# A change to a kernel

A Trainium2 kernel in Tile for eight cores. Each change is traced through the code before it is run; then its result is given, and at the end why.

## The inputs

From the reference program:

~~~python
kernel_name = 'mk_xattn_seq_d1_seqx_r4_661fa9'
~~~

The reference program's inputs, by name, type and shape, before any split over the cores:

~~~text
x: bfloat16 [32, 256, 256]
ctx_768: bfloat16 [32, 256, 192]
L0_xattn_Wq1: bfloat16 [256, 1024]
L0_xattn_Wk1: bfloat16 [256, 1024]
L0_xattn_Wv1: bfloat16 [256, 1024]
L0_xattn_Wo1: bfloat16 [1024, 256]
L0_xattn_bo1: bfloat16 [256]
L0_xattn_Wq2: bfloat16 [256, 1024]
L0_xattn_Wk2: bfloat16 [192, 1024]
L0_xattn_Wv2: bfloat16 [192, 1024]
L0_xattn_Wo2: bfloat16 [1024, 256]
L0_xattn_bo2: bfloat16 [256]
L0_xattn_Wp: bfloat16 [256, 2048]
L0_xattn_bp: bfloat16 [2048]
L0_xattn_W2: bfloat16 [1024, 256]
L0_xattn_b2: bfloat16 [256]
L0_xattn_g1: bfloat16 [256]
L0_xattn_be1: bfloat16 [256]
L0_xattn_g2: bfloat16 [256]
L0_xattn_be2: bfloat16 [256]
L0_xattn_g3: bfloat16 [256]
L0_xattn_be3: bfloat16 [256]
~~~

## The kernel

This version passes the check below.

~~~python
import concourse.bass as bass
from concourse import mybir
from concourse.libnrt import PhysicalAddress, get_dma_mask_from_physical, logical_to_physical_core_id
from concourse.masks import make_identity
ACT = mybir.ActivationFunctionType
ALU = mybir.AluOpType
F32 = mybir.dt.float32
BF = mybir.dt.bfloat16
NB = 4
H = 16
EPS = 1e-5
P = "L0_xattn_"
GROUPS = ((0, 1, 2), (3, 4, 5), (6, 7))
def input_shard_spec():
    c = ("core_a", "core_b", "hbm")
    return {"x": (c, None, None), "ctx_768": (c, None, None)}
def kernel(tc, ins, outs):
    nc = tc.nc
    out = outs[0]
    pe, act, dve, pool, sp = nc.tensor, nc.scalar, nc.vector, nc.gpsimd, nc.sync
    with (
        tc.sbuf_pool(name="const", bufs=1) as cp,
        tc.sbuf_pool(name="work", bufs=2) as wp,
        tc.sbuf_pool(name="att", bufs=2) as ap_,
    ):
        psum = {}
        with tc.block(name="main", schedule_with_timeline_sim=True):
            everyone = [list(range(8))]
            every = cp.tile([128, 8, NB, 512], BF, name="every")
            counts = cp.tile([128, 8], F32, name="counts")
            x_sb = cp.tile([128, NB, 2, 256], BF, name="x_sb")
            c_sb = cp.tile([128, NB, 2, 384], BF, name="c_sb")
            mine = x_sb
            def xload(b):
                sp.dma_start(out=x_sb[:, b], in_=ins["x"][b].rearrange("(t p) d -> p t d", p=128))
            def cload(b, eng=sp):
                eng.dma_start(out=c_sb[:, b, :, 0:192], in_=ins["ctx_768"][b].rearrange("(t p) d -> p t d", p=128))
            def cdup(b, eng):
                eng.tensor_copy(c_sb[:, b, :, 192:384], c_sb[:, b, :, 0:192])
            def wload(name, eng, kp=128, split=1, later=False):
                w = ins[P + name]
                K, N = w.shape
                t = cp.tile([kp, K // kp, N], BF, name="w_" + name)
                n = N // split
                def part(s):
                    eng.dma_start(out=t[:, :, s * n:(s + 1) * n],
                                  in_=w[:, s * n:(s + 1) * n].rearrange("(k p) n -> p k n", p=kp))
                if later:
                    return t, [lambda s=s: part(s) for s in range(split)]
                for s in range(split):
                    part(s)
                return t
            def halfload(name):
                w = ins[P + name]
                t = cp.tile([128, 3, w.shape[1]], BF, name="w_" + name)
                def first():
                    sp.dma_start(out=t[:, 0], in_=w[0:128])
                    sp.dma_start(out=t[0:64, 1], in_=w[128:192])
                def second():
                    sp.dma_start(out=t[64:128, 1], in_=w[0:64])
                    sp.dma_start(out=t[:, 2], in_=w[64:192])
                return t, first, second
            def colload(name, n, eng):
                t0 = cp.tile([128, n], BF, name="cb_" + name)
                with nc.allow_non_contiguous_dma(reason="tiny column vectors"):
                    eng.dma_start(out=t0[:], in_=ins[P + name][:].rearrange("(k p) -> p k", p=128))
                t = cp.tile([128, n], F32, name="cf_" + name)
                pool.tensor_copy(t[:], t0[:])
                return t
            def rowload(name, eng):
                t = cp.tile([128, 256], BF, name="rb_" + name)
                eng.dma_start(out=t[:], in_=ins[P + name][:].partition_broadcast(128))
                return t
            xload(0)
            cload(0, act)
            g1 = colload("g1", 2, sp)
            be1 = colload("be1", 2, act)
            ident = cp.tile([128, 128], BF, name="ident")
            zeros = cp.tile([128, 512], BF, name="zeros")
            dve.memset(zeros[:], 0.0)
            make_identity(nc, ident[:])
            mhalf = cp.tile([128, 2], F32, name="mhalf")
            dve.memset(mhalf[:], -0.5)
            cdup(0, dve)
            Wk2, step1, k2_rest = halfload("Wk2")
            step1()
            Wq1, q_halves = wload("Wq1", act, split=2, later=True)
            Wk1, k_halves = wload("Wk1", sp, split=2, later=True)
            for q_half, k_half in zip(q_halves, k_halves):
                q_half()
                k_half()
            Wv1 = wload("Wv1", act)
            xload(1)
            Wv2, step1, step2 = halfload("Wv2")
            step1()
            step2()
            k2_rest()
            Wo1 = wload("Wo1", sp)
            bo1 = rowload("bo1", sp)
            g2, be2 = colload("g2", 2, sp), colload("be2", 2, sp)
            Wq2 = wload("Wq2", sp)
            xload(2)
            cload(1)
            bo2 = rowload("bo2", sp)
            Wo2 = wload("Wo2", sp)
            g3, be3 = colload("g3", 2, sp), colload("be3", 2, sp)
            xload(3)
            cload(2)
            cload(3)
            Wp = wload("Wp", sp)
            W2 = wload("W2", sp)
            bp = colload("bp", 16, sp)
            b2 = rowload("b2", sp)
            x1s = {}
            xb = cp.tile([128, NB, 2, 256], F32, name="xb")
            x2b = xb
            h3T = cp.tile([128, 2, NB * 256], BF, name="h3T")
            att_in, oTs = {}, {}
            rcs = cp.tile([128, NB, 2, 8, 4], F32, name="rcs")
            def evac(o, i, who):
                if who[0] == "a":
                    act.copy(o, i)
                else:
                    dve.tensor_copy(o, i)
            with tc.psum_pool(name="ps", bufs=1) as ps, tc.manual_schedule(engines={mybir.EngineType.PE}):
                def fill(dt=F32):
                    return psum["fill"](dt)
                psum["fill"] = lambda dt: ps.tile([128, 512 if dt == F32 else 1024], dt, name="f", tag="f", bufs=4)
                def ln_stats(src):
                    mv = wp.tile([128, 2, 2], F32, name="mv", bufs=4)
                    for t in range(2):
                        st = wp.tile([128, 6], F32, name="st", bufs=4)
                        dve.bn_stats(st[:], src[:, t])
                        dve.bn_aggr(mv[:, t], st[:])
                    ve = wp.tile([128, 2], F32, name="ve", bufs=4)
                    rs = wp.tile([128, 2], F32, name="rs", bufs=4)
                    pool.tensor_scalar_add(ve[:], mv[:, :, 1], EPS)
                    pool.tensor_tensor(rs[:], ve[:], mhalf[:], ALU.pow)
                    h = wp.tile([128, 2, 256], BF, name="h", bufs=4)
                    for t in range(2):
                        dve.tensor_scalar(h[:, t], src[:, t], mv[:, t, 0:1], rs[:, t:t + 1], ALU.subtract, ALU.mult)
                    return h
                def ln_T(h, g, be, hT, col0):
                    pt = fill(BF)
                    for k in range(2):
                        for t in range(2):
                            c0 = k * 256 + t * 128
                            pe.transpose(pt[:, c0:c0 + 128], h[:, t, k * 128:(k + 1) * 128], ident[:])
                    for k in range(2):
                        dve.tensor_scalar(hT[:, k, col0:col0 + 256], pt[:, k * 256:(k + 1) * 256],
                                          g[:, k:k + 1], be[:, k:k + 1], ALU.mult, ALU.add)
                def projT(W, rhs, dst):
                    def one(j, who):
                        pt = fill()
                        for m in range(2):
                            mm = 2 * j + m
                            for k in range(2):
                                pe.matmul(pt[:, m * 256:(m + 1) * 256], W[:, k, mm * 128:(mm + 1) * 128], rhs[:, k],
                                          start=(k == 0), stop=(k == 1))
                        evac(dst[:, 2 * j:2 * j + 2].rearrange("p a b -> p (a b)"), pt[:], who)
                    return [(0.525, lambda who, j=j: one(j, who)) for j in range(4)]
                def projV(W, lhs, dst):
                    def one(t, half, who):
                        pt = fill()
                        for k in range(2):
                            pe.matmul(pt[:], lhs[:, k, t * 128:(t + 1) * 128], W[:, k, half * 512:(half + 1) * 512],
                                      start=(k == 0), stop=(k == 1))
                        evac(dst[:, t, half * 8:half * 8 + 8, 0:64], pt[:].rearrange("p (h d) -> p h d", d=64), who)
                    return [(0.525, lambda who, t=t, half=half: one(t, half, who)) for half in range(2) for t in range(2)]
                def halves(W, s, g):
                    return W[64 * g:64 * g + 64, s]
                def evac2(outs, pts, who):
                    for o, pt, e in zip(outs, pts, who):
                        evac(o, pt, e)
                def projT2(W, cT, dst):
                    def one(j, who):
                        pts = [fill(), fill()]
                        for m in range(2):
                            for s in range(3):
                                for g in range(2):
                                    mm = 4 * j + 2 * g + m
                                    pe.matmul(pts[g][:, m * 256:(m + 1) * 256], halves(W, s, g)[:, mm * 128:(mm + 1) * 128],
                                              halves(cT, s, g), start=(s == 0), stop=(s == 2))
                        evac2([dst[:, 4 * j + 2 * g:4 * j + 2 * g + 2].rearrange("p a b -> p (a b)") for g in range(2)],
                              [pt[:] for pt in pts], who)
                    return [(0.79, lambda who, j=j: one(j, who)) for j in range(2)]
                def projV2(W, cT, dst):
                    def one(half, who):
                        pts = [fill(), fill()]
                        for s in range(3):
                            for g in range(2):
                                pe.matmul(pts[g][:], halves(cT, s, g)[:, g * 128:(g + 1) * 128],
                                          halves(W, s, g)[:, half * 512:(half + 1) * 512], start=(s == 0), stop=(s == 2))
                        evac2([dst[:, g, half * 8:half * 8 + 8, 0:64] for g in range(2)],
                              [pt[:].rearrange("p (h d) -> p h d", d=64) for pt in pts], who)
                    return [(0.79, lambda who, half=half: one(half, who)) for half in range(2)]
                def projT2_first(W, cT, dst):
                    def one(j, who):
                        pt = fill()
                        for m in range(2):
                            mm = 2 * j + m
                            pe.matmul(pt[:, m * 256:(m + 1) * 256], W[:, 0, mm * 128:(mm + 1) * 128], cT[:, 0], start=True, stop=False)
                            pe.matmul(pt[:, m * 256:(m + 1) * 256], W[0:64, 1, mm * 128:(mm + 1) * 128], cT[0:64, 1], start=False, stop=True)
                        evac(dst[:, 2 * j:2 * j + 2].rearrange("p a b -> p (a b)"), pt[:], who)
                    return [(0.525, lambda who, j=j: one(j, who)) for j in range(4)]
                def ctx_T(c, cT):
                    pt = fill(BF)
                    for t in range(2):
                        for s in range(3):
                            c0 = s * 256 + t * 128
                            pe.transpose(pt[:, c0:c0 + 128], c[:, t, s * 128:(s + 1) * 128], ident[:])
                    dve.tensor_copy(cT[:].rearrange("p a b -> p (a b)"), pt[:, 0:768])
                def newV(name):
                    V = ap_.tile([128, 2, H, 65], BF, name=name)
                    pool.memset(V[:, :, :, 64:65], 1.0)
                    return V
                def stA(b):
                    h = ln_stats(x_sb[:, b])
                    pool.tensor_tensor(xb[:, b, 0], x_sb[:, b, 0], bo1[:], ALU.add)
                    pool.tensor_tensor(xb[:, b, 1], x_sb[:, b, 1], bo1[:], ALU.add)
                    hT = wp.tile([128, 2, 256], BF, name="hT")
                    qT = ap_.tile([128, 8, 256], BF, name="qT")
                    kT = ap_.tile([128, 8, 256], BF, name="kT")
                    V = newV("V")
                    att_in[b, 1] = (qT, kT, V)
                    qs, ks, vs = projT(Wq1, hT, qT), projT(Wk1, hT, kT), projV(Wv1, hT, V)
                    return [(0.26, lambda who: ln_T(h, g1, be1, hT, 0))] + qs + ks + vs
                def stKV2(b):
                    cT = wp.tile([128, 3, 256], BF, name="cT")
                    qT = ap_.tile([128, 8, 256], BF, name="qT2")
                    kT = ap_.tile([128, 8, 256], BF, name="kT2")
                    V = newV("V2")
                    att_in[b, 2] = (qT, kT, V)
                    if b:
                        cdup(b, pool)
                    ks = projT2(Wk2, cT, kT) if b else projT2_first(Wk2, cT, kT)
                    return [(0.4, lambda who: ctx_T(c_sb[:, b], cT))] + ks + projV2(Wv2, cT, V)
                def oproj(oT, Wo, qt, resid, dst):
                    pt = fill()
                    for c in range(8):
                        pe.matmul(pt[:, 0:256], oT[:, c, qt * 128:(qt + 1) * 128], Wo[:, c], start=(c == 0), stop=(c == 7))
                    dve.tensor_tensor(dst[:, qt], pt[:, 0:256], resid[:, qt], ALU.add)
                def stO1(b, hs):
                    x1 = wp.tile([128, 2, 256], F32, name="x1", bufs=3)
                    def o(qt):
                        oproj(oTs[b, 1], Wo1, qt, xb[:, b], x1)
                        if qt == 1:
                            hs["h"] = ln_stats(x1)
                            x1b = wp.tile([128, 2, 256], F32, name="x1b", bufs=3)
                            for t in range(2):
                                pool.tensor_tensor(x1b[:, t], x1[:, t], bo2[:], ALU.add)
                            x1s[b] = x1b
                    return [(1.05, lambda who: o(0)), (1.05, lambda who: o(1))]
                def stQ2(b, hs):
                    h2T = wp.tile([128, 2, 256], BF, name="h2T")
                    return [(0.26, lambda who: ln_T(hs["h"], g2, be2, h2T, 0))] + projT(Wq2, h2T, att_in[b, 2][0])
                def stO2(b, hs):
                    x2 = wp.tile([128, 2, 256], F32, name="x2")
                    def stats():
                        hs["h"] = ln_stats(x2)
                        for t in range(2):
                            pool.tensor_tensor(x2b[:, b, t], x2[:, t], b2[:], ALU.add)
                    def o(qt):
                        oproj(oTs[b, 2], Wo2, qt, x1s[b], x2)
                        if qt == 1 and b != 2:
                            stats()
                    hs["stats"] = stats
                    return [(1.05, lambda who: o(0)), (1.05, lambda who: o(1)),
                            (0.26, lambda who: ln_T(hs["h"], g3, be3, h3T, b * 256))]
                def du_S(b, layer, j):
                    qT, kT, V = att_in[b, layer]
                    Es = []
                    Ss = [ps.tile([128, 2, 2, 256], F32, name="s", tag="s", bufs=2) for _ in range(2)]
                    for i, S in enumerate(Ss):
                        p = 2 * j + i
                        for kt in range(2):
                            for h in range(2):
                                pe.matmul(S[:, h, kt], kT[64 * h:64 * h + 64, p, kt * 128:(kt + 1) * 128],
                                          qT[64 * h:64 * h + 64, p], start=True, stop=True)
                    for S in Ss:
                        E = ap_.tile([128, 2, 2, 256], BF, name="E", bufs=4)
                        act.activation(E[:].rearrange("p h k q -> p (h k q)"), S[:].rearrange("p h k q -> p (h k q)"),
                                       ACT.Exp, scale=0.125)
                        Es.append(E)
                    return Es
                def du_PV(b, layer, p, E):
                    V = att_in[b, layer][2]
                    pv = ps.tile([128, 512], F32, name="pv", tag="f", bufs=4)
                    for qt in range(2):
                        for h in range(2):
                            c0 = (2 * qt + h) * 65
                            for kt in range(2):
                                pe.matmul(pv[:, c0:c0 + 65], E[:, h, kt, qt * 128:(qt + 1) * 128], V[:, kt, 2 * p + h],
                                          start=(kt == 0), stop=(kt == 1))
                    v3 = pv[:, 0:260].rearrange("p (a d) -> p a d", d=65)
                    rc = rcs[:, b, layer - 1, p]
                    dve.reciprocal(rc, v3[:, :, 64])
                    o = ap_.tile([128, 2, 128], BF, name="o", bufs=4)
                    dve.tensor_tensor(o[:].rearrange("p q (h d) -> p (q h) d", d=64), v3[:, :, 0:64],
                                      rc.unsqueeze(2).broadcast_to([128, 4, 64]), ALU.mult)
                    return o
                def du_T(units):
                    tt = fill(BF)
                    for i, (b, layer, p, o) in enumerate(units):
                        for qt in range(2):
                            pe.transpose(tt[:, i * 256 + qt * 128:i * 256 + (qt + 1) * 128], o[:, qt], ident[:])
                    b, layer, p, _ = units[0]
                    if p == 0:
                        oTs[b, layer] = ap_.tile([128, 8, 256], BF, name="oT", bufs=3)
                    dve.tensor_copy(oTs[b, layer][:, p:p + 2].rearrange("p a b -> p (a b)"), tt[:, 0:512])
                load = {"a": 0.0, "v": 0.0}
                def run(item, who=None):
                    cost, f, kind = item
                    if kind == "k":
                        load["a"] += 0.48
                        load["v"] += 0.6
                        f("va")
                        return
                    if kind != "e":
                        f("v")
                        load["v"] += {"t": 0.6, "c": 0.4, "o": 0.7}[kind]
                        return
                    who = who or min("av", key=lambda e: load[e])
                    load[who] += 0.48 if who == "a" else 0.6
                    f(who)
                SLOTS = [(0, 1), (1, 1), (0, 2), (2, 1), (1, 2), (3, 1), (2, 2), (3, 2)]
                start = {k: 4 * i for i, k in enumerate(SLOTS)}
                todo = []
                def add(release, deadline, units, kind, get):
                    todo.append([release, deadline, len(todo), units, kind, get])
                issued = set()
                lazy, hs3 = {}, {}
                def part(key, make, i):
                    def get():
                        if key not in lazy:
                            lazy[key] = make()
                        return lazy[key][i]
                    get.key, get.first = key, i == 0
                    return get
                def proj_deadlines(s):
                    return [s - 1.6, s - 0.6, s + 0.4, s + 1.4], [s, s, s + 2, s + 2]
                for b in range(NB):
                    s1, s2 = start[b, 1], start[b, 2]
                    mk = lambda b=b: stA(b)
                    r1 = start[b - 2, 1] + 5 if b >= 2 else -9
                    dk, dv = proj_deadlines(s1)
                    add(r1 - 1, s1 - 2 if b else -5, 0.5, "t", part(("A", b), mk, 0))
                    for j in range(4):
                        first = b == 0 and j == 0
                        add(r1, -3 if first else dk[j], 1, "e", part(("A", b), mk, 1 + j))
                        add(r1, -2 if first else dk[j], 1, "e", part(("A", b), mk, 5 + j))
                        add(r1, dv[j], 1, "e", part(("A", b), mk, 9 + j))
                    mk = lambda b=b: stKV2(b)
                    r2 = start[b - 2, 2] + 5 if b >= 2 else -9
                    dk, dv = proj_deadlines(s2)
                    early = b == 0
                    add(r2 - 1, -6 if early else s2 - 3, 0.8, "c", part(("K", b), mk, 0))
                    for j in range(4 if early else 0):
                        add(r2, (-4, -4, -2.5, dk[3])[j], 1, "e", part(("K", b), mk, 1 + j))
                    for j in range(2):
                        if not early:
                            add(r2, s2 + (-2, 0)[j], 1.5, "k", part(("K", b), mk, 1 + j))
                        add(r2, s2 + (-1, 1)[j], 1.5, "k", part(("K", b), mk, (5 if early else 3) + j))
                    hs = {}
                    mo = lambda b=b, hs=hs: stO1(b, hs)
                    mq = lambda b=b, hs=hs, kv=part(("K", b), lambda b=b: stKV2(b), 0): kv() and stQ2(b, hs)
                    add(s1 + 5, max(s1 + 5, s2 - 5), 2, "o", part(("O", b), mo, 0))
                    add(s1 + 5, max(s1 + 5, s2 - 5), 2, "o", part(("O", b), mo, 1))
                    add(s1 + 6, max(s1 + 6, s2 - 3), 0.5, "t", part(("Q", b), mq, 0))
                    for j in range(4):
                        add(s1 + 7, s2 + j - 2.6, 1, "e", part(("Q", b), mq, 1 + j))
                    hs = hs3[b] = {}
                    mp = lambda b=b, hs=hs: stO2(b, hs)
                    add(s2 + 5, (s2 + 12 if b else s2 + 11), 2, "o", part(("P", b), mp, 0))
                    add(s2 + 5, (s2 + 13 if b else s2 + 11), 2, "o", part(("P", b), mp, 1))
                    add(s2 + 8, s2 + 13, 0.5, "t", part(("P", b), mp, 2))
                order = {"A": 0, "K": 0, "Q": 0, "O": 0, "P": 0}
                def pick(i, budget):
                    got = []
                    while True:
                        paired = any(t[4] == "k" for t in got)
                        ready = sorted((t for t in todo if t[0] <= i and (t[4] not in "ek" or t[5].key in issued)
                                        and not (paired and t[4] == "k")), key=lambda t: (t[1], t[2]))
                        if not ready or (ready[0][1] > i and sum(t[3] for t in got) + ready[0][3] > budget + 0.3):
                            break
                        todo.remove(ready[0])
                        got.append(ready[0])
                    return got
                def fills_for(i, last):
                    units = sum(t[3] for t in todo if t[0] <= last)
                    got = pick(i, units / (last + 1 - i))
                    rank = {"k": 3, "e": 0, "o": 1, "c": 2, "t": 2}
                    got.sort(key=lambda t: rank[t[4]])
                    return [(t[3], t[5], t[4]) for t in got]
                def issue(t, who=None):
                    cost, get, kind = t
                    issued.add(get.key)
                    run((cost, get()[1], kind), who)
                pend = {}
                def du(spec, fills):
                    fills = list(fills)
                    for e in load:
                        load[e] = max(0.0, load[e] - 3.9)
                    Es = du_S(*spec) if spec else None
                    if Es:
                        load["a"] += 1.85
                    first = [f for f in fills if f[2] == "e"]
                    def one(who):
                        if first:
                            f = first.pop(0)
                            fills.remove(f)
                            issue(f, who)
                        elif any(f[2] == "g" for f in fills):
                            f = next(f for f in fills if f[2] == "g")
                            fills.remove(f)
                            f[1]()
                    if "T" in pend:
                        du_T(pend.pop("T"))
                        load["v"] += 0.35
                    one("v")
                    prev = pend.pop("E", None)
                    Ts = []
                    if prev:
                        pb, pl, pj, pE = prev
                        for k in range(2):
                            Ts.append((pb, pl, 2 * pj + k, du_PV(pb, pl, 2 * pj + k, pE[k])))
                            load["v"] += 0.45
                    for f in fills:
                        if f[2] == "g":
                            f[1]()
                        else:
                            issue(f)
                    if Ts:
                        pend["T"] = Ts
                    if Es:
                        pend["E"] = (*spec, Es)
                warm = fill()
                for _ in range(9):
                    pe.matmul(warm[:], zeros[:, 0:128], zeros[:], start=True, stop=True)
                stA0 = part(("A", 0), lambda: stA(0), 0)
                stA0()
                pre = sorted((t for t in todo if t[1] < -1.7), key=lambda t: (t[1], t[2]))
                for t in pre:
                    todo.remove(t)
                    issue((t[3], t[5], t[4]))
                n_du = 4 * len(SLOTS)
                for i, (b, layer) in enumerate(SLOTS):
                    for j in range(4):
                        ff = fills_for(4 * i + j, n_du - 1)
                        print('DU', 4*i+j, [(f[1].key, f[2]) for f in ff])
                        du((b, layer, j), ff)
                def geglu(fT, t0, n, lo, ms=range(8), between=()):
                    rhs = [h3T[:, k, t0:t0 + n] for k in range(2)]
                    for m in ms:
                        pg, pa = psum["s"]()[:, 0].rearrange("p k q -> p (k q)"), psum["fill"](F32)
                        for half, pt in ((1, pg), (0, pa)):
                            mm = m + 8 * half
                            for k in range(2):
                                pe.matmul(pt[:, 0:n], Wp[:, k, mm * 128:(mm + 1) * 128], rhs[k],
                                          start=(k == 0), stop=(k == 1))
                        ge = wp.tile([128, 512], BF, name="ge", bufs=3)
                        act.activation(ge[:, 0:n], pg[:, 0:n], ACT.Gelu, bias=bp[:, 8 + m:9 + m])
                        dve.scalar_tensor_tensor(fT[m // 4][:, m % 4, lo:lo + n], pa[:, 0:n], bp[:, m:m + 1], ge[:, 0:n], ALU.add, ALU.mult)
                        for f in between[m:m + 1]:
                            f()
                def down(b, fT, lo, tiles=(0, 1)):
                    py = []
                    def step(i):
                        if i == 0:
                            py.append(psum["fill"](F32))
                        pt, n = py[0], len(tiles)
                        for k in range(i * n, i * n + n):
                            t, c = tiles[k // 8], k % 8
                            pe.matmul(pt[:, t * 256:t * 256 + 256], fT[c // 4][:, c % 4, lo + t * 128:lo + t * 128 + 128], W2[:, c],
                                      start=(c == 0), stop=(c == 7))
                        if i == 7:
                            w = slice(tiles[0] * 256, tiles[-1] * 256 + 256)
                            dve.tensor_tensor(mine[:, b].rearrange("p t d -> p (t d)")[:, w], pt[:, w],
                                              x2b[:, b].rearrange("p t d -> p (t d)")[:, w], ALU.add)
                    return [lambda i=i: step(i) for i in range(8)]
                def run_all(steps):
                    for f in steps:
                        f()
                def newf():
                    return [ap_.tile([128, 4, 512], BF, name="f" + tag, tag=tag) for tag in ("qT", "kT")]
                def rest_of_geglu(fT, ln=None):
                    run_all(down(0, fT, 0))
                    d = down(1, fT, 256)
                    geglu(fT, 512, 256, 0, range(4), d)
                    if ln:
                        ln("v")
                    geglu(fT, 512, 256, 0, range(4, 8), d)
                    geglu(fT, 768, 128, 256, range(8), down(2, fT, 0))
                    geglu(fT, 896, 128, 384, range(8), down(3, fT, 256, (0,)))
                    run_all(down(3, fT, 256, (1,)))
                psum["s"] = lambda: ps.tile([128, 2, 2, 256], F32, name="s", tag="s", bufs=2)
                fT = newf()
                gq = [(2, lambda m=m: geglu(fT, 0, 512, 0, m), "g") for m in ((0, 1), (2, 3), (4, 5), (6, 7))]
                left = {b: [t[5]()[1] for t in sorted(todo, key=lambda t: t[2]) if t[5].key[1] == b] for b in range(NB)}
                for b in range(NB - 1):
                    for f in left[b][:-1]:
                        f("v")
                du(None, gq[:1])
                gq[1][1]()
                du_T(pend.pop("T"))
                hs3[2]["stats"]()
                gq[2][1]()
                for f in left[3][:2]:
                    f("v")
                ok = wp.tile([128, 512], BF, name="ge", bufs=3)[:, 0:256]
                cnt = wp.tile([128, 1], F32, name="cnt", bufs=1)
                ones = cp.tile([128, 1], F32, name="ones")
                flag = wp.tile([1, 1], mybir.dt.int32, name="flag", bufs=1)
                rflat = rcs[:].rearrange("p a b c d -> p (a b c d)")
                pool.memset(ones[:], 1.0)
                dve.tensor_scalar(ok, rflat, 1e-20, None, ALU.is_ge)
                dve.scalar_tensor_tensor(ok, rflat, 1e20, ok, ALU.is_le, ALU.mult, accum_out=cnt[:])
                with tc.collective(replica_groups=everyone, shared_outs=[counts[:]], sems=1) as c1:
                    c1.remote_dma_broadcast_einops(counts[:].unsqueeze(2), cnt[:], remote_sem=c1.sems[0], repeat="R p f -> S p R f")
                    c1.wait_inc(c1.sems[0], 16, acquire=[counts[:]])
                    gq[3][1]()
                    for b in range(NB - 1):
                        for f in left[b][-1:]:
                            f("v")
                    pf = fill()
                    total = wp.tile([1, 1], F32, name="total", bufs=1)
                    rest_of_geglu(fT, left[3][2])
                    pe.matmul(pf[0:1, 0:8], ones[:], counts[:], start=True, stop=True)
                    dve.reduce_sum(total[:], pf[0:1, 0:8], axis=mybir.AxisListType.X)
                    dve.tensor_copy(flag[:], total[:])
        PIECES = [(0, 0, 512), (1, 0, 512), (2, 0, 512), (3, 0, 256), (3, 256, 512)]
        def store(b, lo, hi, first):
            o4 = out.rearrange("(r b) (t p) d -> b t p r d", b=NB, p=128)
            for t in range(lo // 256, hi // 256):
                sp.dma_start(out=o4[b, t][:, first:], in_=every[:, first:, b, t * 256:(t + 1) * 256])
        def gather(cc):
            for arm in tc.SwitchCoreId([mybir.EngineType.Pool, mybir.EngineType.SP]):
                r = arm.logical % 8
                phys = [logical_to_physical_core_id(arm.logical - r + q, arm.node_id_4) for q in range(8)]
                to = PhysicalAddress.from_phys(phys[0], node_id=arm.node_id_4)
                masks = [get_dma_mask_from_physical(q, to.phys) for q in phys]
                if r == 0:
                    cc.wait_entry_barrier(synchronizes=[every[:]])
                own = out.rearrange("(r b) (t p) d -> r b p t d", b=NB, p=128)[0]
                for sem, (b, lo, hi) in zip(cc.sems, PIECES):
                    if r:
                        cc.remote_dma(every[:, r, b, lo:hi], mine[:, b].rearrange("p t d -> p (t d)")[:, lo:hi],
                                      remote_sem=sem, pid=to.pnc, routing_id=to.rid, dma_engine_mask=masks[r])
                    else:
                        if lo == 0:
                            sp.dma_start(out=own[b], in_=mine[:, b])
                        cc.wait_inc(sem, sum(m.bit_count() for m in masks[1:]), acquire=[every[:, 1:, b, lo:hi]])
                        store(b, lo, hi, 1)
        def safe_attention(hq, Wq, qT, kT, V, keys):
            for c, f in projT(Wq, hq, qT) + keys:
                f("vv")
            oT = ap_.tile([128, 8, 256], BF, name="oT", bufs=3)
            for p in range(8):
                for qt in range(2):
                    o = ap_.tile([128, 2, 128], BF, name="o", bufs=4)
                    for h in range(2):
                        r = slice(64 * h, 64 * h + 64)
                        S = psum["s"]()[:, 0].rearrange("p k q -> p (k q)")
                        pe.matmul(S[:, 0:256], qT[r, p, qt * 128:(qt + 1) * 128], kT[r, p], start=True, stop=True)
                        nm = wp.tile([128, 2], F32, name="nm", bufs=2)
                        dve.reduce_max(nm[:, 0:1], S[:, 0:256], axis=mybir.AxisListType.X)
                        dve.tensor_scalar(nm[:, 1:2], nm[:, 0:1], -0.125, None, ALU.mult)
                        E = ap_.tile([128, 2, 2, 256], BF, name="E", bufs=4)
                        e, eT = E[:, 0, 0], E[:, 0, 1]
                        act.activation(e, S[:, 0:256], ACT.Exp, scale=0.125, bias=nm[:, 1:2])
                        pt = fill(BF)
                        for kt in range(2):
                            pe.transpose(pt[:, kt * 128:(kt + 1) * 128], e[:, kt * 128:(kt + 1) * 128], ident[:])
                        dve.tensor_copy(eT, pt[:, 0:256])
                        pv = fill()
                        for kt in range(2):
                            pe.matmul(pv[:, 0:65], eT[:, kt * 128:(kt + 1) * 128], V[:, kt, 2 * p + h],
                                      start=(kt == 0), stop=(kt == 1))
                        rc = wp.tile([128, 2], F32, name="rc", bufs=2)
                        dve.reciprocal(rc[:, 0:1], pv[:, 64:65])
                        dve.tensor_scalar(o[:, 0, 64 * h:64 * h + 64], pv[:, 0:64], rc[:, 0:1], None, ALU.mult)
                    pt = fill(BF)
                    pe.transpose(pt[:, 0:128], o[:, 0], ident[:])
                    dve.tensor_copy(oT[:, p, qt * 128:(qt + 1) * 128], pt[:, 0:128])
            return oT
        def safe_batch(b):
            xf = wp.tile([128, 2, 256], BF, name="h", bufs=4)
            cf = c_sb[:, 0]
            sp.dma_start(out=xf[:], in_=ins["x"][bass.ds(b, 1)].rearrange("o (t p) d -> p (o t) d", p=128))
            for c0 in (0, 192):
                sp.dma_start(out=cf[:, :, c0:c0 + 192], in_=ins["ctx_768"][bass.ds(b, 1)].rearrange("o (t p) d -> p (o t) d", p=128))
            qT = ap_.tile([128, 8, 256], BF, name="qT")
            kT = ap_.tile([128, 8, 256], BF, name="kT")
            hT = wp.tile([128, 2, 256], BF, name="hT")
            ln_T(ln_stats(xf), g1, be1, hT, 0)
            V = newV("V")
            oT = safe_attention(hT, Wq1, qT, kT, V, projT(Wk1, hT, kT) + projV(Wv1, hT, V))
            x1 = wp.tile([128, 2, 256], F32, name="x1", bufs=3)
            xr = wp.tile([128, 2, 256], F32, name="x1b", bufs=3)
            for t in range(2):
                dve.tensor_tensor(xr[:, t], xf[:, t], bo1[:], ALU.add)
                oproj(oT, Wo1, t, xr, x1)
            hT = wp.tile([128, 2, 256], BF, name="hT")
            ln_T(ln_stats(x1), g2, be2, hT, 0)
            cT = wp.tile([128, 3, 256], BF, name="cT")
            ctx_T(cf, cT)
            V = newV("V")
            oT = safe_attention(hT, Wq2, qT, kT, V, projT2(Wk2, cT, kT) + projV2(Wv2, cT, V))
            x2 = wp.tile([128, 2, 256], F32, name="x2")
            xr = wp.tile([128, 2, 256], F32, name="x1b", bufs=3)
            for t in range(2):
                dve.tensor_tensor(xr[:, t], x1[:, t], bo2[:], ALU.add)
                oproj(oT, Wo2, t, xr, x2)
            hT = wp.tile([128, 2, 256], BF, name="hT")
            ln_T(ln_stats(x2), g3, be3, hT, 0)
            dve.tensor_copy(h3T[:, :, bass.ds(b * 256, 256)], hT[:])
            xr = wp.tile([128, 2, 256], F32, name="x1b", bufs=3)
            for t in range(2):
                dve.tensor_tensor(xr[:, t], x2[:, t], b2[:], ALU.add)
            dve.tensor_copy(x2b[:, bass.ds(b, 1)].rearrange("p o a b -> p (o a) b"), xr[:])
        with tc.collective(replica_groups=everyone, shared_outs=[every[:]], sems=len(PIECES)) as cc:
            gather(cc)
        good = nc.values_load(flag[0:1, 0:1], min_val=0, max_val=262144,
                              skip_runtime_bounds_check_because="a count of at most 262144 table entries")
        with tc.If(good != 262144), tc.psum_pool(name="ps3", bufs=1) as ps:
            psum["s"] = lambda: ps.tile([128, 2, 2, 256], F32, name="s", tag="s", bufs=2)
            psum["fill"] = lambda dt: ps.tile([128, 512 if dt == F32 else 1024], dt, name="f", tag="f", bufs=4)
            with tc.For_i(0, NB, 1) as b:
                safe_batch(b)
            fT = newf()
            geglu(fT, 0, 512, 0)
            rest_of_geglu(fT)
            with tc.collective(replica_groups=everyone, shared_outs=[every[:]], sems=1, stream="retry") as c2:
                inc = c2.remote_dma_broadcast_einops(
                    every[:].rearrange("p r b f -> p r (b f)"), mine[:].rearrange("p b t d -> p (b t d)"),
                    remote_sem=c2.sems[0], repeat="R p f -> S p R f")
                c2.wait_inc(c2.sems[0], inc, acquire=[every[:]])
            for b in range(NB):
                store(b, 0, 512, 0)
~~~

## The check

Each version is built for the chip and then run in the instruction-level simulator with its race detector on. The run must end, and the outputs must be finite and agree with the reference within bounds. A version can fail by a data race, a semaphore race, a deadlock, NaN or inf, wrong values, a read of memory that it has not written, or a refusal by the build. The simulator fills memory that was never written with NaN and refuses most reads of bytes that still belong to an earlier tile. Tile gives a tile its slot at its first write; tiles of one tag take their slots in the order in which the code first writes them, while other ready work may be reordered; a deadlock over slots is found when the kernel is built.

## Change 1, to the kernel above

~~~diff
--- before.py
+++ after.py
@@ -126,6 +126,7 @@
                 def fill(dt=F32):
                     return psum["fill"](dt)
                 psum["fill"] = lambda dt: ps.tile([128, 512 if dt == F32 else 1024], dt, name="f", tag="f", bufs=4)
+                psum["s"] = lambda: ps.tile([128, 2, 2, 256], F32, name="s", tag="s", bufs=2)
                 def ln_stats(src):
                     mv = wp.tile([128, 2, 2], F32, name="mv", bufs=4)
                     for t in range(2):
@@ -167,6 +168,9 @@
                                       start=(k == 0), stop=(k == 1))
                         evac(dst[:, t, half * 8:half * 8 + 8, 0:64], pt[:].rearrange("p (h d) -> p h d", d=64), who)
                     return [(0.525, lambda who, t=t, half=half: one(t, half, who)) for half in range(2) for t in range(2)]
+                def pair():
+                    s = psum["s"]()
+                    return [s[:, g].rearrange("p k q -> p (k q)") for g in range(2)]
                 def halves(W, s, g):
                     return W[64 * g:64 * g + 64, s]
                 def evac2(outs, pts, who):
@@ -174,7 +178,7 @@
                         evac(o, pt, e)
                 def projT2(W, cT, dst):
                     def one(j, who):
-                        pts = [fill(), fill()]
+                        pts = pair()
                         for m in range(2):
                             for s in range(3):
                                 for g in range(2):
@@ -182,17 +186,17 @@
                                     pe.matmul(pts[g][:, m * 256:(m + 1) * 256], halves(W, s, g)[:, mm * 128:(mm + 1) * 128],
                                               halves(cT, s, g), start=(s == 0), stop=(s == 2))
                         evac2([dst[:, 4 * j + 2 * g:4 * j + 2 * g + 2].rearrange("p a b -> p (a b)") for g in range(2)],
-                              [pt[:] for pt in pts], who)
+                              pts, who)
                     return [(0.79, lambda who, j=j: one(j, who)) for j in range(2)]
                 def projV2(W, cT, dst):
                     def one(half, who):
-                        pts = [fill(), fill()]
+                        pts = pair()
                         for s in range(3):
                             for g in range(2):
                                 pe.matmul(pts[g][:], halves(cT, s, g)[:, g * 128:(g + 1) * 128],
                                           halves(W, s, g)[:, half * 512:(half + 1) * 512], start=(s == 0), stop=(s == 2))
                         evac2([dst[:, g, half * 8:half * 8 + 8, 0:64] for g in range(2)],
-                              [pt[:].rearrange("p (h d) -> p h d", d=64) for pt in pts], who)
+                              [pt.rearrange("p (h d) -> p h d", d=64) for pt in pts], who)
                     return [(0.79, lambda who, half=half: one(half, who)) for half in range(2)]
                 def projT2_first(W, cT, dst):
                     def one(j, who):
@@ -318,17 +322,17 @@
                         return
                     if kind != "e":
                         f("v")
-                        load["v"] += {"t": 0.6, "c": 0.4, "o": 0.7}[kind]
+                        load["v"] += {"t": 0.7, "c": 0.9, "o": 1.2}[kind]
                         return
                     who = who or min("av", key=lambda e: load[e])
                     load[who] += 0.48 if who == "a" else 0.6
                     f(who)
-                SLOTS = [(0, 1), (1, 1), (0, 2), (2, 1), (1, 2), (3, 1), (2, 2), (3, 2)]
+                SLOTS = [(0, 1), (1, 1), (0, 2), (2, 1), (3, 1), (1, 2), (2, 2), (3, 2)]
                 start = {k: 4 * i for i, k in enumerate(SLOTS)}
                 todo = []
                 def add(release, deadline, units, kind, get):
                     todo.append([release, deadline, len(todo), units, kind, get])
-                issued = set()
+                issued = {}
                 lazy, hs3 = {}, {}
                 def part(key, make, i):
                     def get():
@@ -375,11 +379,14 @@
                     add(s2 + 5, (s2 + 13 if b else s2 + 11), 2, "o", part(("P", b), mp, 1))
                     add(s2 + 8, s2 + 13, 0.5, "t", part(("P", b), mp, 2))
                 order = {"A": 0, "K": 0, "Q": 0, "O": 0, "P": 0}
+                now = [-9]
+                def settled(t, i):
+                    return t[4] != "t" or t[5].key[0] == "A" or issued.get(("O" if t[5].key[0] == "Q" else "P", t[5].key[1]), 99) <= i - 2
                 def pick(i, budget):
                     got = []
                     while True:
                         paired = any(t[4] == "k" for t in got)
-                        ready = sorted((t for t in todo if t[0] <= i and (t[4] not in "ek" or t[5].key in issued)
+                        ready = sorted((t for t in todo if t[0] <= i and (t[4] not in "ek" or t[5].key in issued) and settled(t, i)
                                         and not (paired and t[4] == "k")), key=lambda t: (t[1], t[2]))
                         if not ready or (ready[0][1] > i and sum(t[3] for t in got) + ready[0][3] > budget + 0.3):
                             break
@@ -394,7 +401,7 @@
                     return [(t[3], t[5], t[4]) for t in got]
                 def issue(t, who=None):
                     cost, get, kind = t
-                    issued.add(get.key)
+                    issued[get.key] = now[0]
                     run((cost, get()[1], kind), who)
                 pend = {}
                 def du(spec, fills):
@@ -446,6 +453,7 @@
                 n_du = 4 * len(SLOTS)
                 for i, (b, layer) in enumerate(SLOTS):
                     for j in range(4):
+                        now[0] = 4 * i + j
                         ff = fills_for(4 * i + j, n_du - 1)
                         print('DU', 4*i+j, [(f[1].key, f[2]) for f in ff])
                         du((b, layer, j), ff)
@@ -493,7 +501,6 @@
                     geglu(fT, 768, 128, 256, range(8), down(2, fT, 0))
                     geglu(fT, 896, 128, 384, range(8), down(3, fT, 256, (0,)))
                     run_all(down(3, fT, 256, (1,)))
-                psum["s"] = lambda: ps.tile([128, 2, 2, 256], F32, name="s", tag="s", bufs=2)
                 fT = newf()
                 gq = [(2, lambda m=m: geglu(fT, 0, 512, 0, m), "g") for m in ((0, 1), (2, 3), (4, 5), (6, 7))]
                 left = {b: [t[5]()[1] for t in sorted(todo, key=lambda t: t[2]) if t[5].key[1] == b] for b in range(NB)}
~~~

### Trace

1. The diff in order.
 - `psum["s"]` is set at the top of the PSUM block (tag "s", 2 bufs, 4 KiB per partition each); the later identical definition is removed.
 - `pair()` returns two 512-column views of one "s" tile; `projT2` and `projV2` use it in place of two `fill()` tiles, with the evacuation views adapted.
 - `load["v"]` weights for kinds t, c and o change.
 - `SLOTS` exchanges (1, 2) and (3, 1).
 - `issued` becomes a dict from key to DU number; `now` is a one-element list, set in the main loop.
 - `settled(t, i)` becomes a further condition in `pick`. It touches the order in which h2T, qT2 and oT are written.

2. PSUM space and banks. One "s" tile is 2·2·256·4 = 4096 bytes, so two banks; two slots take 4 banks. Tag "f" takes 4 slots of one bank (512 fp32, or 1024 bf16, each 2048 bytes). The total is 8 banks, as before. `s[:, g]` is 2·256 fp32 = 2048 bytes, so g = 0 and g = 1 fall in different banks. In `projT2` the operands for g = 0 start at partition 0 and for g = 1 at partition 64, two row tiles. The Trainium skill's PSUM page forbids different row tiles in one bank at once; here each has its own bank. Closed.

3. Can the "s" rotation lock? In `du`, `du_S` first writes two S tiles and issues both Exp reads before any fill; a "k" item then takes one "s" tile and evacuates it inside the same `one`. Each write in rotation waits only for readers already issued in the code. In `evac2` with "va", the DVE and ACT copies read different banks. The name is defined before `pair` first runs, and the retry branch rebinds it to `ps3`. No cycle.

4. The slot exchange. `start` becomes (0,1)=0, (1,1)=4, (0,2)=8, (2,1)=12, (3,1)=16, (1,2)=20, (2,2)=24, (3,2)=28. Tag "oT" has 3 bufs; its tiles are first written in that order, two DUs after each start: 2, 6, 10, 14, 18, 22, 26, 30. The tile at 14 needs O(0) done: deadline 5. At 18 it needs O(1): deadline max(9, 15) = 15. At 22 it needs P(0): deadline 19. At 26 it needs O(2): deadline 19. At 30 it needs O(3): deadline 23. Each reader comes earlier in the code, so this tag does not lock.

5. Tag "x1b" has 3 bufs: the fourth tile comes with O(3), released at 21, and needs x1b of batch 0, whose last reader is P(0), issued by 19. That holds.

6. Can `settled` let `ln_T(hs["h"], ...)` run before both O parts are out? `issued[("O", b)]` is written by part 0 alone as well. However `pick` takes only `ready[0]` by deadline, and both O parts have an earlier deadline than Q's "t" item with no later release. So part 1 goes first, and `rank` places "o" before "t". No KeyError.

7. Can `settled` delay Q too far? The items for batch 0, with s1 = 0 and s2 = 8, are:
 - `add(s1 + 5, max(s1 + 5, s2 - 5), 2, "o", ...)`: release 5, deadline 5, for both parts.
 - `add(s1 + 6, max(s1 + 6, s2 - 3), 0.5, "t", ...)`: release 6, deadline 6.
 - `add(s1 + 7, s2 + j - 2.6, 1, "e", ...)`: release 7, deadlines 5.4, 6.4, 7.4, 8.4.

8. By hand, new code. DU 5: both O parts are ready and overdue, so they are picked; `issued[("O", 0)] = 5`. Nothing issues them earlier, as `pre` takes only deadlines below -1.7. DU 6: for Q's "t", `settled` tests 5 <= 6 - 2, which is false, so it is held. DU 7: 5 <= 5 is true, so "t" is picked, being past its deadline.

9. Can the Q "e" items be picked in that same DU 7? `pick` requires `t[5].key in issued` for kinds "e" and "k". The key ("Q", 0) enters `issued` only inside `issue`, which runs in `du` after `fills_for(7)` has returned. While `pick(7)` runs the key is absent, so no Q "e" item can be taken. The earliest is `pick(8)`.

10. DU 8 has spec (0, 2, 0). `du` begins with `Es = du_S(*spec) if spec else None`; the fills follow through `one("v")` and the loop at the end. `du_S(0, 2, 0)` takes `qT, kT, V = att_in[0, 2]` and issues matmuls with `qT[64 * h:64 * h + 64, p]` for p = 0 and 1. Those columns are written only by `projT(Wq2, h2T, att_in[b, 2][0])`, chunk j = 0, through `dst[:, 2 * j:2 * j + 2]`. That chunk is among the fills of DU 8, after `du_S` in the code.

11. Does anything else write qT2 of batch 0 earlier? `stKV2(0)` only creates the tile; its items write kT2 and V2. The retry path uses other tiles. So at that matmul the tile has had no write at all and holds no slot from one. In the earlier code "t" was picked at DU 6 and chunk 0 at DU 7, before DU 8; the two-DU delay removes exactly that margin. PE order is pinned by `manual_schedule`, and a dependency tracker cannot make a read wait for a write that the code issues afterwards.

12. Other batches: b = 1 has O by 15, "t" by 17 and "e" from 18, before 20. For b = 2, O is by 19, "t" by 21 and "e" by 22, before 24. For b = 3, O is by 23, "t" by 25 and "e" from 26, before 28. Only batch 0 is short.

13. Weighing: the PSUM regrouping and slot order hold. The batch 0 query chunk is read in DU 8 ahead of its first write, on every schedule, since it follows from Python trace order. The forecast is a read of an unwritten tile; an alternative showing is NaN through the Exp, or a stall over a tile with no slot, but the read itself is met first.

Verdict before the run: it reads memory that it has not written, or goes out of bounds (chance of passing: 4 in 100).

### Result

The version read memory that it had not written, or went out of bounds.

~~~text
concourse.bass_interp.WorkerFailure: Worker process crashed during simulation: 1 (exit code 1), 2 (exit code 1), 3 (exit code 1), 4 (exit code 1), 5 (exit code 1), 6 (exit code 1), 7 (exit code 1), 8 (exit code 1)
Worker 1 raised RuntimeError: Attempt to read data for sbuf tensor qT2_228 (id: 54) accessed memory that's uninitialized
(The other workers' errors are in this exception's `raised`, and on stderr.)
~~~

## Trying a fix

Steps 8 to 10: `qT2_228` is batch 0's `qT2`, read in DU 8. A repair must restore its lead: exempt only `("Q", 0)`. The same delay leaves `("P", 1)`'s "t" item after DU 31, behind the first `geglu` reads of `h3T`; that tail order needs mending too.

~~~diff
--- before.py
+++ after.py
@@ -382,5 +382,5 @@
                 now = [-9]
                 def settled(t, i):
-                    return t[4] != "t" or t[5].key[0] == "A" or issued.get(("O" if t[5].key[0] == "Q" else "P", t[5].key[1]), 99) <= i - 2
+                    return t[4] != "t" or t[5].key[0] == "A" or t[5].key == ("Q", 0) or issued.get(("O" if t[5].key[0] == "Q" else "P", t[5].key[1]), 99) <= i - 2
                 def pick(i, budget):
                     got = []
@@ -506,5 +506,5 @@
                 left = {b: [t[5]()[1] for t in sorted(todo, key=lambda t: t[2]) if t[5].key[1] == b] for b in range(NB)}
                 for b in range(NB - 1):
-                    for f in left[b][:-1]:
+                    for f in left[b][:-1] if b == 2 else left[b]:
                         f("v")
                 du(None, gq[:1])
@@ -527,7 +527,6 @@
                     c1.wait_inc(c1.sems[0], 16, acquire=[counts[:]])
                     gq[3][1]()
-                    for b in range(NB - 1):
-                        for f in left[b][-1:]:
-                            f("v")
+                    for f in left[2][-1:]:
+                        f("v")
                     pf = fill()
                     total = wp.tile([1, 1], F32, name="total", bufs=1)
~~~

Batch 0 issues O in DU 5, its transpose in DU 6 and chunks 0 and 1 in DU 7, before DU 8. By hand, P(1) ends in DU 30, so its transpose stays unsettled at DU 31; it now runs before `geglu` reads columns 256 to 511. Batch 2's last item keeps its place. PSUM stays at 8 banks. The risks are a slip in the budget count and the new "s" rotation. Chance of passing: 85 in 100.

The patched version passed the check.

The run confirms that the patched version no longer reads an unwritten tile; it was not run on a chip. The patch cures the fault by restoring the earlier issue order. It gives up the two-DU gap for batch 0's Q transpose. The two tail hunks rest on a hand count, and no run tested them alone. Earlier deadlines for batch 1's P parts in `add` would be another place to mend.

## Why change 1 failed

A read takes what the code has issued before it. `du` calls `du_S` before its fills, so a query chunk must be issued in an earlier DU. Before the change "t" went out in DU 6, its release, and chunk 0 in DU 7, held until then by its own release and by the gate on `issued`. Both fitted before DU 8.

By hand count, the same rule covers the tail: an item that `settled` still holds after DU 31 falls to `left`, and batch 1's share must precede the first `geglu` there. No run showed that fault by itself.

The code settles that a chip would be harmed: the score matmuls would use whatever bytes the slot held, since their producer is issued later. No chip run is shown.

The trace in hindsight. Steps 8 to 11 decided it, and the message confirms the `qT2` read. Step 12 followed only the Q items of the other batches; the "t" items of P, which `settled` delays as well, were left uncounted. Its last sentence is therefore false for the change as a whole: by the hand count batch 1's write of `h3T` is late too. The last sentence of step 1 is wrong about oT: `settled` holds back only "t" items, while `du_T` writes oT outside the queue, and the tile it should have named is `h3T`. The patched version keeps the `pair()` regrouping and the exchanged `SLOTS`, so steps 2 to 5 stand in the simulator.

To carry over. When a change delays an item in a hand-made issue order, count the later items gated on its key as well, and check that each of them still comes before the first read that the code issues of what that item writes, also where the loop ends and leftovers are run.
